# A change to a kernel

A Trainium2 kernel in Tile for eight cores. Each change is traced through the code before it is run; then its result is given, and at the end why.

## The kernel

This version passes the check below.

~~~python
import concourse.bass as bass
import concourse.tile as tile
from concourse import mybir
from concourse.masks import make_identity, make_upper_triangular
from concourse.kernels.custom_comms.mesh import tile_mesh_allgather_device
F32 = mybir.dt.float32
I32 = mybir.dt.int32
BF = mybir.dt.bfloat16
ACT = mybir.ActivationFunctionType
OP = mybir.AluOpType
D = 512
DI = 1024
NH = 16
HD = 64
DP = 2192
L = 1024
BLOCKS = [2, 2, 2, 2]
NB = len(BLOCKS)
NCH = max(BLOCKS)
BT = NCH * 128
EPS = 1e-5
LN2 = 0.6931471805599453
GROUPS = [list(range(8))]
def input_shard_spec():
    b = ("core_a", "core_b", "hbm")
    return {"L0_attn_x": (b, None, None), "L0_c": (b, None)}
def kernel(tc, ins, outs):
    nc = tc.nc
    out = outs[0]
    x_in = ins["L0_attn_x"]
    v, s, g, t = nc.vector, nc.scalar, nc.gpsimd, nc.tensor
    with (
        tc.sbuf_pool(name="const", bufs=1) as const,
        tc.sbuf_pool(name="work", bufs=2) as work,
        tc.sbuf_pool(name="small", bufs=2) as small,
        tc.psum_pool(name="psB", bufs=8) as psB,
        tc.tile_pool(name="dram", bufs=3, space=bass.MemoryType.DRAM) as dram,
    ):
        def B(shape=(128, 512), dt=F32):
            return psB.tile(list(shape), dt, name="B")
        def G2(shape, dt=BF):
            return work.tile(list(shape), dt, name="g2", bufs=8)
        def F2(shape, dt=BF):
            return work.tile(list(shape), dt, name="f2", bufs=6)
        def TH():
            return work.tile([128, 512], BF, name="th", bufs=4)
        cr4 = TH()[0:4, 0:128]
        nc.sync.dma_start(out=cr4, in_=ins["L0_c"][:, :].rearrange("o (k p) -> (o k) p", p=128))
        wm_view = ins["L0_wmod"][:, :].rearrange("(k p) n -> p k n", p=128)
        def load_wmod(i):
            w = work.tile([128, 4, 512], BF, name="raw", bufs=3)
            nc.sync.dma_start(out=w[:], in_=wm_view[:, :, i * 512:(i + 1) * 512])
            return w
        def load_x(c, name="xt"):
            xt = work.tile([128, D], BF, name=name, bufs=2 if name == "xt" else 1)
            nc.sync.dma_start(out=xt[:], in_=x_in[0, c * 128:(c + 1) * 128, :])
            return xt
        wm_pre = {1: load_wmod(1), 0: load_wmod(0)}
        x_pre = {c: load_x(c) for c in range(2)}
        vrow = TH()[0:40, 0:128]
        rows = ((0, ins["L0_attn_ln_w"][:, :].rearrange("l (k p) -> (l k) p", p=128)),
                (8, ins["L0_attn_ln_b"][:, :].rearrange("l (k p) -> (l k) p", p=128)),
                (16, ins["L0_attn_rms_w"][:, :].rearrange("l (k p) -> (l k) p", p=128)),
                (32, ins["L0_ffn_mu_r"][:].rearrange("(k p) -> k p", p=128)),
                (36, ins["L0_ffn_mu_k"][:].rearrange("(k p) -> k p", p=128)))
        for r0, ap in rows:
            nc.gpsimd.dma_start(out=vrow[r0:r0 + ap.shape[0]], in_=ap)
        rb = const.tile([128, 3, 2, NH], BF, name="rb")
        for i, n in enumerate(("dt_bias", "A_log", "D")):
            nc.gpsimd.dma_start(out=rb[:, i], in_=ins[f"L0_attn_{n}"][:, :].unsqueeze(0).to_broadcast([128, 2, NH]))
        wrow = TH()[0:18]
        nc.gpsimd.dma_start(out=wrow, in_=ins["L0_attn_conv_w"][:, :, :].rearrange("l (f p) q -> (l f) (p q)", p=128))
        crow = const.tile([128, 1152], BF, name="crow")
        v.memset(crow[:], 0.0)
        for l in range(2):
            nc.gpsimd.dma_start(out=crow[32 * l:32 * l + 1], in_=ins["L0_attn_conv_b"][l].unsqueeze(0))
        winT, woT = [], []
        for l in range(2):
            winT.append(const.tile([128, 4, DP], BF, name=f"winT{l}"))
            woT.append(const.tile([128, 8, D], BF, name=f"woT{l}"))
        wf = {n: const.tile([128, 4, D], BF, name=f"w{n}T") for n in "rkv"}
        nc.sync.dma_start_transpose(out=winT[0][:], in_=ins["L0_attn_in_proj_w"][0])
        nc.sync.dma_start_transpose(out=woT[0][:], in_=ins["L0_attn_out_proj_w"][0])
        def late_weights():
            nc.sync.dma_start_transpose(out=winT[1][:], in_=ins["L0_attn_in_proj_w"][1])
            nc.sync.dma_start_transpose(out=woT[1][:], in_=ins["L0_attn_out_proj_w"][1])
            for n in "krv":
                nc.sync.dma_start_transpose(out=wf[n][:], in_=ins[f"L0_ffn_W_{n}"][:, :])
        ident = const.tile([128, 128], BF, name="ident")
        make_identity(nc, ident[:])
        mhalf = const.tile([128, 1], F32, name="mhalf")
        v.memset(mhalf[:], -0.5)
        pc0 = B((128, 4), BF)
        t.transpose(pc0[:], cr4, ident[0:4, 0:4])
        cf = small.tile([128, 4], F32, name="cf")
        th0 = small.tile([128, 4], F32, name="cth")
        s.activation(th0[:], pc0[:], ACT.Tanh, scale=0.5)
        v.tensor_scalar(out=cf[:], in0=pc0[:], scalar1=0.5, scalar2=None, op0=OP.mult)
        csf = const.tile([128, 4], F32, name="csf")
        v.scalar_tensor_tensor(out=csf[:], in0=th0[:], scalar=1.0, in1=cf[:], op0=OP.add, op1=OP.mult)
        cs = const.tile([128, 3, 4], BF, name="cs")
        for i in range(3):
            v.tensor_copy(out=cs[:, i], in_=csf[:])
            if i < 2:
                v.tensor_tensor(out=csf[:], in0=csf[:], in1=cs[:, i], op=OP.subtract)
        def make_csb():
            res = []
            for i in range(3):
                pb = TH()
                v.tensor_copy(out=pb[:].rearrange("p (k m) -> p k m", k=4), in_=cs[:, i].unsqueeze(2).to_broadcast([128, 4, 128]))
                res.append(pb)
            return res
        csb = make_csb()
        def mod_row(i, csb):
            w = wm_pre.pop(i, None) or load_wmod(i)
            ps = B()
            for q in range(3):
                for k in range(4):
                    t.matmul(ps[:], csb[q][:, 128 * k:128 * k + 128], w[:, k, :], start=q + k == 0, stop=q + k == 5)
            return ps
        ca1 = const.tile([128, D], BF, name="ca1")
        v.tensor_scalar(out=ca1[:], in0=mod_row(1, csb)[:], scalar1=1.0, scalar2=None, op0=OP.add)
        sa = const.tile([128, D], BF, name="sa")
        v.tensor_copy(out=sa[:], in_=mod_row(0, csb)[:])
        pv0 = B((128, 40), BF)
        t.transpose(pv0[:], vrow, ident[0:40, 0:40])
        vcol = const.tile([128, 40], F32, name="vcol")
        v.tensor_copy(out=vcol[:], in_=pv0[:])
        lnw = [vcol[:, 0:4], vcol[:, 4:8]]
        lnb = [vcol[:, 8:12], vcol[:, 12:16]]
        rmsw = [vcol[:, 16:24], vcol[:, 24:32]]
        mur, muk = vcol[:, 32:36], vcol[:, 36:40]
        dtb, negA, diag, DI_ = [], [], [], []
        for l in range(2):
            dtb.append(rb[:, 0, l])
            na = const.tile([128, NH], F32, name=f"negA{l}")
            s.activation(na[:], rb[:, 1, l], ACT.Exp)
            v.tensor_scalar(out=na[:], in0=na[:], scalar1=-1.0, scalar2=None, op0=OP.mult)
            negA.append(na)
        U = const.tile([128, 128], F32, name="U")
        make_upper_triangular(nc, U[:], 1.0, True)
        ones = const.tile([128, 128], F32, name="ones")
        g.memset(ones[:], 1.0)
        Lt, Rt, C0t, C1t, Btt, Pt, Ft = [], [], [], [], [], [], []
        for i in range(3):
            lt = const.tile([99, NCH, 2, 128], BF, name=f"Lt{i}")
            if i == 0:
                g.memset(lt[:], 0.0)
                for q in range(2):
                    sl = lt[0:96, :, q, 64 * q:64 * q + 64]
                    g.affine_select(out=sl, in_=sl, compare_op=OP.is_ge, fill=-1e9, base=-32,
                                    pattern=[[0, NCH], [-1, 64]], channel_multiplier=1)
                g.memset(lt[0:32], 0.0)
                g.memset(lt[96:99], 1.0)
                for q, fill in enumerate((0.0, -1e9)):
                    sl = lt[96:99, :, :, 64 * q:64 * q + 64].rearrange("p c q s -> p (c q) s")
                    g.affine_select(out=sl, in_=sl, compare_op=OP.is_ge, fill=fill, base=1,
                                    pattern=[[0, 2 * NCH], [0, 64]], channel_multiplier=-1)
            else:
                g.tensor_copy(out=lt[:], in_=Lt[0][:])
            Lt.append(lt)
            c0 = const.tile([128, BT], BF, name=f"C0{i}")
            c1 = const.tile([128, BT], BF, name=f"C1{i}")
            g.memset(c0[64:128], 0.0)
            g.memset(c1[0:64], 0.0)
            C0t.append(c0)
            C1t.append(c1)
            Ft.append(const.tile([96, NCH, 128], BF, name=f"Ft{i}"))
        for i in range(2):
            rt = const.tile([99, NH, 128], BF, name=f"Rt{i}")
            if i == 0:
                g.memset(rt[:], 0.0)
                r2 = rt[0:96].rearrange("p h (q t) -> p (h q) t", q=2)
                g.affine_select(out=r2, in_=r2, compare_op=OP.not_equal, fill=1.0, base=-32,
                                pattern=[[0, 2 * NH], [-1, 64]], channel_multiplier=1)
                for p0 in (0, -16):
                    g.affine_select(out=rt[0:32], in_=rt[0:32], compare_op=OP.not_equal, fill=-1.0, base=p0,
                                    pattern=[[-1, NH], [0, 128]], channel_multiplier=1)
                g.memset(rt[96:99, :, 0:64], 1.0)
            else:
                g.tensor_copy(out=rt[:], in_=Rt[0][:])
            Rt.append(rt)
            bt = const.tile([128, 192], BF, name=f"Bt{i}")
            g.memset(bt[:], 0.0)
            Btt.append(bt)
            pt = const.tile([128, NCH, 4, 32], BF, name=f"Pt{i}")
            g.memset(pt[:], 0.0)
            Pt.append(pt)
        hot = []
        for l in range(2):
            o = const.tile([128, BT], BF, name=f"hot{l}")
            g.memset(o[:], 0.0)
            g.memset(o[32 * l:32 * l + 1], 1.0)
            hot.append(o)
        pw0 = B((128, 4, 18), BF)
        wr = wrow.rearrange("r (p q) -> r q p", q=4)
        for q in range(4):
            t.transpose(pw0[:, q, :], wr[:, q, :], ident[0:18, 0:18])
        cw = const.tile([128, 18, 4], BF, name="cw")
        v.tensor_scalar(out=cw[:], in0=pw0[:].rearrange("p q f -> p f q"), scalar1=0.5, scalar2=None, op0=OP.mult)
        def layer_consts(l, eng):
            cr = crow[32 * l:32 * l + 1]
            v.tensor_scalar(out=cr, in0=cr, scalar1=0.5, scalar2=None, op0=OP.mult)
            dg = const.tile([128, 36, 128], BF, name=f"diag{l}")
            wq = cw[:, 9 * l:9 * l + 9].rearrange("p f q -> p (f q)")
            for a in (32, 0, 8, 16, 24):
                b = min(a + 8, 36)
                eng.tensor_tensor(out=dg[:, a:b], in0=ident[:].unsqueeze(1).to_broadcast([128, b - a, 128]),
                                  in1=wq[:, a:b].unsqueeze(2).to_broadcast([128, b - a, 128]), op=OP.mult)
            diag.append(dg)
            di = const.tile([128, NH, 128], BF, name=f"DI{l}")
            for a in (0, 8):
                eng.tensor_tensor(out=di[:, a:a + 8], in0=ident[:].unsqueeze(1).to_broadcast([128, 8, 128]),
                                  in1=rb[:, 2, l, a:a + 8].unsqueeze(2).to_broadcast([128, 8, 128]), op=OP.mult)
            DI_.append(di)
        late = {}
        def late_mod():
            csb2 = make_csb()
            def gate(i, mul):
                ps = mod_row(i, csb2)
                sg = F2([128, D], F32)
                v.tensor_scalar(out=sg[:], in0=ps[:], scalar1=0.0, scalar2=2.0 * mul, op0=OP.is_ge, op1=OP.mult)
                v.tensor_scalar(out=sg[:], in0=sg[:], scalar1=-mul, scalar2=None, op0=OP.add)
                ab = F2([128, D], F32)
                s.activation(ab[:], ps[:], ACT.Abs)
                v.tensor_scalar(out=ab[:], in0=ab[:], scalar1=0.25, scalar2=None, op0=OP.max)
                o = const.tile([128, D], BF, name=f"gate{i}")
                v.tensor_tensor(out=o[:], in0=sg[:], in1=ab[:], op=OP.mult)
                return o
            late["ga"] = gate(2, 1.0)
            late["gb"] = gate(5, 0.5)
            ps = B()
            for j in range(8):
                if j % 4 == 0:
                    w = load_wmod(3 + j // 4)
                for k in range(4):
                    c0 = j % 4 * 128
                    t.matmul(ps[:, j:j + 1], w[:, k, c0:c0 + 128], cs[:, 0, k:k + 1], start=k == 0, stop=k == 3)
            sbc = const.tile([128, 8], F32, name="sbc")
            v.tensor_copy(out=sbc[:], in_=ps[:, 0:8])
            v.tensor_scalar(out=sbc[:, 4:8], in0=sbc[:, 4:8], scalar1=1.0, scalar2=None, op0=OP.add)
            late["sbc"] = sbc
        def fold_rms(l, eng):
            for k in range(8):
                eng.tensor_scalar(out=woT[l][:, k, :], in0=woT[l][:, k, :], scalar1=rmsw[l][:, k:k + 1], scalar2=None,
                                op0=OP.mult)
        def stats(src):
            st = small.tile([128, 6], F32, name="st", bufs=4)
            v.bn_stats(out=st[:], in_=src)
            mv = small.tile([128, 2], F32, name="mv", bufs=4)
            v.bn_aggr(out=mv[:], in_=st[:])
            rs = small.tile([128, 1], F32, name="rs", bufs=4)
            v.tensor_scalar(out=rs[:], in0=mv[:, 1:2], scalar1=EPS, scalar2=None, op0=OP.add)
            g.tensor_tensor(out=rs[:], in0=rs[:], in1=mhalf[:], op=OP.pow)
            return mv, rs
        def layernorm(src, dst):
            mv, rs = stats(src)
            v.tensor_scalar(out=dst, in0=src, scalar1=mv[:, 0:1], scalar2=rs[:], op0=OP.subtract, op1=OP.mult)
        hres = {}
        state = [[None, None], [None, None]]
        rawprev = [None, None]
        seq = [0]
        cseq = [0]
        def make_h0(c):
            hres[c] = work.tile([128, D], BF, name="h", bufs=6)
            xt = x_pre.pop(c, None) or load_x(c)
            mv, rs = stats(xt[:])
            h0 = F2([128, D], F32)
            v.scalar_tensor_tensor(out=h0[:], in0=xt[:], scalar=mv[:, 0:1], in1=ca1[:], op0=OP.subtract, op1=OP.mult)
            v.scalar_tensor_tensor(out=hres[c][:], in0=h0[:], scalar=rs[:], in1=sa[:], op0=OP.mult, op1=OP.add)
        def transposed(srcs, wcol, bcol, dst, off):
            n = len(srcs) * 128
            ps = B((128, 4, n), BF)
            for j, src in enumerate(srcs):
                for k in range(4):
                    t.transpose(ps[:, k, j * 128:(j + 1) * 128], src[:, k * 128:(k + 1) * 128], ident[:])
            for k in range(4):
                s.activation(dst[:, k, off:off + n], ps[:, k, :], ACT.Identity, scale=wcol[:, k:k + 1],
                             bias=bcol[:, k:k + 1])
        def mamba_head(l, b):
            W = winT[l]
            c_first = sum(BLOCKS[:b])
            nch = BLOCKS[b]
            bt_ = nch * 128
            bi = seq[0] % 3
            pi_ = seq[0] % 2
            seq[0] += 1
            hn = []
            for j in range(nch):
                c = c_first + j
                if l == 0:
                    make_h0(c)
                n = work.tile([128, D], BF, name="hn", bufs=2)
                layernorm(hres[c][:], n[:])
                hn.append(n)
            hT = work.tile([128, 4, bt_], BF, name="hT", bufs=3)
            transposed(hn, lnw[l], lnb[l], hT, 0)
            pdt = B((128, nch, NH))
            for j in range(nch):
                for k in range(4):
                    t.matmul(pdt[:, j, :], hT[:, k, j * 128:(j + 1) * 128], W[:, k, 2176:2192], start=k == 0, stop=k == 3)
            def sm(name):
                return small.tile([128, nch * NH], F32, name=name)
            def r3(ap):
                return ap.rearrange("p (c h) -> p c h", c=nch)
            X = sm("X")
            v.tensor_tensor(out=r3(X[:]), in0=pdt[:], in1=dtb[l].unsqueeze(1).to_broadcast([128, nch, NH]), op=OP.add)
            u = sm("u")
            v.scalar_tensor_tensor(out=u[:], in0=X[:], scalar=-1.0, in1=X[:], op0=OP.mult, op1=OP.min)
            s.activation(u[:], u[:], ACT.Exp)
            y0 = sm("y0")
            v.tensor_scalar(out=y0[:], in0=u[:], scalar1=-0.30685282, scalar2=1.0, op0=OP.mult, op1=OP.add)
            v.tensor_tensor(out=y0[:], in0=y0[:], in1=u[:], op=OP.mult)
            E0 = sm("E0")
            s.activation(E0[:], y0[:], ACT.Exp)
            den, num = sm("den"), sm("num")
            v.scalar_tensor_tensor(out=den[:], in0=u[:], scalar=1.0, in1=E0[:], op0=OP.add, op1=OP.add)
            v.scalar_tensor_tensor(out=num[:], in0=u[:], scalar=1.0, in1=E0[:], op0=OP.add, op1=OP.subtract)
            v.reciprocal(out=den[:], in_=den[:])
            v.tensor_tensor(out=num[:], in0=num[:], in1=den[:], op=OP.mult)
            v.scalar_tensor_tensor(out=y0[:], in0=num[:], scalar=2.0, in1=y0[:], op0=OP.mult, op1=OP.add)
            dt = sm("dt")
            v.scalar_tensor_tensor(out=dt[:], in0=X[:], scalar=0.0, in1=y0[:], op0=OP.max, op1=OP.add)
            a = sm("a")
            v.tensor_tensor(out=r3(a[:]), in0=r3(dt[:]), in1=negA[l][:].unsqueeze(1).to_broadcast([128, nch, NH]), op=OP.mult)
            ld = sm("ld")
            v.tensor_scalar(out=ld[:], in0=dt[:].bitcast(I32), scalar1=LN2 / 2 ** 23, scalar2=-(127 - 0.043) * LN2,
                            op0=OP.mult, op1=OP.add)
            E1 = sm("E0")
            s.activation(E1[:], ld[:], ACT.Exp)
            den, num = sm("den"), sm("num")
            v.tensor_tensor(out=den[:], in0=dt[:], in1=E1[:], op=OP.add)
            v.tensor_tensor(out=num[:], in0=dt[:], in1=E1[:], op=OP.subtract)
            v.reciprocal(out=den[:], in_=den[:])
            v.tensor_tensor(out=num[:], in0=num[:], in1=den[:], op=OP.mult)
            v.scalar_tensor_tensor(out=ld[:], in0=num[:], scalar=2.0, in1=ld[:], op0=OP.mult, op1=OP.add)
            pc = B((128, 2, nch, NH))
            t.matmul(pc[:, 0], U[:], r3(a[:]), start=True, stop=True)
            t.matmul(pc[:, 1], ones[:], r3(a[:]), start=True, stop=True)
            e = small.tile([128, nch, NH], F32, name="e", bufs=3)
            s.activation(e[:], pc[:, 0], ACT.Exp)
            dend = small.tile([128, nch, 8], F32, name="dend", bufs=3)
            s.activation(dend[0:64], pc[0:64, 1, :, 0:8], ACT.Exp)
            s.activation(dend[64:128], pc[64:128, 1, :, 8:16], ACT.Exp)
            cc = sm("cc")
            v.tensor_tensor(out=r3(cc[:]), in0=pc[:, 0], in1=r3(ld[:]), op=OP.subtract)
            P_ = Pt[pi_][:, 0:nch]
            v.tensor_copy(out=P_[:, :, 0, 0:NH], in_=r3(cc[:]))
            v.tensor_tensor(out=P_[:, :, 0, NH:32], in0=r3(cc[:]), in1=P_[:, :, 0, 0:NH], op=OP.subtract)
            v.tensor_copy(out=P_[:, :, 2, 0:NH], in_=pc[:, 0])
            v.tensor_tensor(out=P_[:, :, 2, NH:32], in0=pc[:, 0], in1=P_[:, :, 2, 0:NH], op=OP.subtract)
            wv = small.tile([128, nch, NH], F32, name="wv", bufs=3)
            v.tensor_tensor(out=wv[:], in0=pc[:, 1], in1=r3(cc[:]), op=OP.subtract)
            s.activation(wv[:], wv[:], ACT.Exp)
            pT = B((128, nch, 128), BF)
            for j in range(nch):
                t.transpose(pT[:, j, :], P_[:, j].rearrange("p q h -> p (q h)"), ident[:])
            Lc, Fc = Lt[bi], Ft[bi]
            v.tensor_copy(out=Lc[0:32, 0:nch], in_=pT[0:32].unsqueeze(2).to_broadcast([32, nch, 2, 128]))
            v.tensor_copy(out=Fc[64:96, 0:nch], in_=pT[64:96])
            return dict(W=W, hT=hT, bi=bi, e=e, dend=dend, wv=wv, c_first=c_first, nch=nch, bt_=bt_)
        def mamba_mid(l, ctx):
            W, hT, bi, nch, bt_ = ctx["W"], ctx["hT"], ctx["bi"], ctx["nch"], ctx["bt_"]
            raw = work.tile([128, 9, 3 + BT], BF, name="raw", bufs=3)
            if rawprev[l] is None:
                g.memset(raw[:, :, 0:3], 0.0)
            else:
                rp, o = rawprev[l]
                g.tensor_copy(out=raw[:, :, 0:3], in_=rp[:, :, o:o + 3])
            rawprev[l] = (raw, bt_)
            for f0 in (8, 0, 2, 4, 6):
                nf = 1 if f0 == 8 else 2
                ps = B((128, nf, bt_))
                for f in range(nf):
                    for k in range(4):
                        o = DI + (f0 + f) * 128
                        t.matmul(ps[:, f, :], W[:, k, o:o + 128], hT[:, k, :], start=k == 0, stop=k == 3)
                s.copy(out=raw[:, f0:f0 + nf, 3:3 + bt_], in_=ps[:])
            pb = B((128, bt_))
            t.matmul(pb[:], crow[:, 1024:1152], hot[l][:, 0:bt_], start=True, stop=False)
            for k in range(4):
                t.matmul(pb[:], diag[l][:, 32 + k, :], raw[:, 8, k:k + bt_], start=False, stop=k == 3)
            tb = work.tile([128, bt_], BF, name="tb", bufs=1)
            s.activation(tb[:], pb[:], ACT.Tanh)
            BC = work.tile([128, bt_], BF, name="BC", bufs=3)
            v.scalar_tensor_tensor(out=BC[:], in0=tb[:], scalar=1.0, in1=pb[:], op0=OP.add, op1=OP.mult)
            C0, C1 = C0t[bi], C1t[bi]
            nc.sync.dma_start(out=C0[0:64, 0:bt_], in_=BC[64:128])
            g.tensor_copy(out=C1[64:128, 0:bt_], in_=BC[64:128])
            ctx.update(raw=raw, BC=BC, C0=C0, C1=C1)
        def mamba_chunk(l, ctx, j):
                W, hT, e, dend, wv, raw, BC, C0, C1 = (ctx[n] for n in ("W", "hT", "e", "dend", "wv", "raw", "BC", "C0", "C1"))
                Lc, Fc = Lt[ctx["bi"]], Ft[ctx["bi"]]
                c = ctx["c_first"] + j
                ci = cseq[0] % 2
                cseq[0] += 1
                sl = slice(j * 128, (j + 1) * 128)
                Rc = Rt[ci]
                nc.sync.dma_start(out=Rc[96:98].rearrange("o h t -> o (h t)"), in_=Fc[64:96, j, :])
                xs = work.tile([128, NH, HD], BF, name="xs", bufs=3)
                xs2 = xs[:].rearrange("p h d -> p (h d)")
                for n in range(2):
                    px = B()
                    t.matmul(px[:], hot[l][:, 0:128], crow[:, n * 512:(n + 1) * 512], start=True, stop=False)
                    for f in range(4):
                        for k in range(4):
                            t.matmul(px[:, f * 128:(f + 1) * 128], raw[:, 4 * n + f, j * 128 + k:j * 128 + k + 128],
                                     diag[l][:, (4 * n + f) * 4 + k, :], start=False, stop=(k == 3 and f == 3))
                    tx = TH()
                    s.activation(tx[:], px[:], ACT.Tanh)
                    v.scalar_tensor_tensor(out=xs2[:, n * 512:(n + 1) * 512], in0=tx[:], scalar=1.0, in1=px[:], op0=OP.add, op1=OP.mult)
                pg = B((128, 128))
                t.matmul(pg[:], BC[:, sl], C0[:, sl], start=True, stop=True)
                G = work.tile([128, 128], BF, name="G")
                s.copy(out=G[:], in_=pg[:])
                M = []
                for n in range(2):
                    m = G2([128, 8, 128])
                    for q in range(2):
                        pe = B((128, 8, 64))
                        t.matmul(pe[:], Lc[:, j, q, :], Rc[:, 8 * n:8 * n + 8, 64 * q:64 * q + 64], start=True, stop=True)
                        s.activation(m[:, :, 64 * q:64 * q + 64], pe[:], ACT.Exp)
                    v.tensor_tensor(out=m[:], in0=m[:], in1=G[:].unsqueeze(1).to_broadcast([128, 8, 128]), op=OP.mult)
                    M.append(m)
                Sf, Sb = state[l]
                t1 = None
                if c > 0:
                    t1 = G2([128, NH, HD])
                    for n, Cn in enumerate((C0, C1)):
                        pi = B((128, 8, HD))
                        t.matmul(pi[:].rearrange("p h d -> p (h d)"), Cn[:, sl], Sb[:], start=True, stop=True)
                        v.tensor_tensor(out=t1[:, 8 * n:8 * n + 8], in0=pi[:],
                                        in1=e[:, j, 8 * n:8 * n + 8].unsqueeze(2).to_broadcast([128, 8, HD]), op=OP.mult)
                if c < 7:
                    xw = G2([128, NH, HD])
                    g.tensor_tensor(out=xw[:], in0=xs[:], in1=wv[:, j, :].unsqueeze(2).to_broadcast([128, NH, HD]), op=OP.mult)
                    pbt = B((128, 128), BF)
                    t.transpose(pbt[:], BC[:, sl], ident[:])
                    Bt = Btt[ci]
                    v.tensor_copy(out=Bt[:, 64:128], in_=pbt[:, 0:HD])
                    pst = B()
                    t.matmul(pst[:], Bt[:, 64:192], xw[:, 0:8, :].rearrange("p h d -> p (h d)"), start=True, stop=False)
                    t.matmul(pst[:], Bt[:, 0:128], xw[:, 8:16, :].rearrange("p h d -> p (h d)"), start=False, stop=True)
                    if c == 0:
                        Sf = const.tile([128, 512], F32, name=f"S{l}")
                        v.tensor_copy(out=Sf[:], in_=pst[:])
                    else:
                        g.tensor_tensor(out=Sf[:].rearrange("p (h d) -> p h d", h=8), in0=Sf[:].rearrange("p (h d) -> p h d", h=8),
                                        in1=dend[:, j, :].unsqueeze(2).to_broadcast([128, 8, HD]), op=OP.mult)
                        v.tensor_tensor(out=Sf[:], in0=Sf[:], in1=pst[:], op=OP.add)
                    Sb = work.tile([128, 512], BF, name="Sb", bufs=3)
                    s.copy(out=Sb[:], in_=Sf[:])
                    state[l] = [Sf, Sb]
                sz = work.tile([128, DI], BF, name="sz", bufs=2)
                for n in range(2):
                    pz = B()
                    for k in range(4):
                        t.matmul(pz[:], hT[:, k, sl], W[:, k, n * 512:(n + 1) * 512], start=k == 0, stop=k == 3)
                    tz = TH()
                    s.activation(tz[:], pz[:], ACT.Tanh, scale=0.5)
                    v.scalar_tensor_tensor(out=sz[:, n * 512:(n + 1) * 512], in0=tz[:], scalar=1.0, in1=pz[:], op0=OP.add, op1=OP.mult)
                for n in range(2):
                    py = B()
                    for h in range(8):
                        t.matmul(py[:, h * HD:(h + 1) * HD], DI_[l][:, 8 * n + h, :], xs[:, 8 * n + h, :], start=h == 0, stop=False)
                    if t1 is not None:
                        t.matmul(py[:], ident[:], t1[:, 8 * n:8 * n + 8, :].rearrange("p h d -> p (h d)"), start=False, stop=False)
                    for h in range(8):
                        t.matmul(py[:, h * HD:(h + 1) * HD], M[n][:, h, :], xs[:, 8 * n + h, :], start=False, stop=h == 7)
                    hs = slice(n * 512, (n + 1) * 512)
                    v.tensor_tensor(out=sz[:, hs], in0=py[:], in1=sz[:, hs], op=OP.mult)
                sq = G2([128, DI])
                ss = small.tile([128, 1], F32, name="ss", bufs=3)
                s.activation(sq[:], sz[:], ACT.Square, accum_out=ss[:])
                g.tensor_scalar(out=ss[:], in0=ss[:], scalar1=1.0 / DI, scalar2=4 * EPS, op0=OP.mult, op1=OP.add)
                g.tensor_tensor(out=ss[:], in0=ss[:], in1=mhalf[:], op=OP.pow)
                pyt = B((128, 8, 128), BF)
                for k in range(8):
                    t.transpose(pyt[:, k, :], sz[:, k * 128:(k + 1) * 128], ident[:])
                yT = G2([128, 8, 128])
                v.tensor_copy(out=yT[:], in_=pyt[:])
                po = B()
                for k in range(8):
                    t.matmul(po[:], yT[:, k, :], woT[l][:, k, :], start=k == 0, stop=k == 7)
                v.scalar_tensor_tensor(out=hres[c][:], in0=po[:], scalar=ss[:], in1=hres[c][:], op0=OP.mult, op1=OP.add)
        fprev = [None]
        def ffn(b):
            nch = BLOCKS[b]
            bt_ = nch * 128
            c_first = sum(BLOCKS[:b])
            hn, x1 = [], []
            for j in range(nch):
                c = c_first + j
                h = F2([128, D], F32)
                x1.append(h)
                g.tensor_tensor(out=h[:], in0=hres[c][:], in1=late["ga"][:], op=OP.mult)
                g.tensor_tensor(out=h[:], in0=h[:], in1=load_x(c, "xf")[:], op=OP.add)
                n = work.tile([128, D], BF, name="hn", bufs=2)
                layernorm(h[:], n[:])
                hn.append(n)
            fT = work.tile([128, 4, 2 + bt_], BF, name="fT")
            if fprev[0] is None:
                g.memset(fT[:, :, 0:2], 0.0)
            else:
                fp, o = fprev[0]
                g.tensor_copy(out=fT[:, :, 0:2], in_=fp[:, :, o:o + 2])
            fprev[0] = (fT, bt_)
            sbc = late["sbc"]
            transposed(hn, sbc[:, 4:8], sbc[:, 0:4], fT, 2)
            dl = F2([128, 4, bt_])
            g.tensor_tensor(out=dl[:], in0=fT[:, :, 2:2 + bt_], in1=fT[:, :, 1:1 + bt_], op=OP.subtract)
            mix = []
            for mu in (muk, mur):
                m = F2([128, 4, bt_])
                for k in range(4):
                    v.scalar_tensor_tensor(out=m[:, k, :], in0=dl[:, k, :], scalar=mu[:, k:k + 1], in1=fT[:, k, 1:1 + bt_],
                                           op0=OP.mult, op1=OP.add)
                mix.append(m)
            xk, xr = mix
            ka = F2([128, 4, bt_])
            for m2 in range(2):
                pk = B((128, 2, bt_))
                for mm in range(2):
                    for k in range(4):
                        o = (m2 * 2 + mm) * 128
                        t.matmul(pk[:, mm, :], wf["k"][:, k, o:o + 128], xk[:, k, :], start=k == 0, stop=k == 3)
                s.activation(ka[:, m2 * 2:m2 * 2 + 2, :], pk[:], ACT.Relu)
            g.tensor_tensor(out=ka[:], in0=ka[:], in1=ka[:], op=OP.mult)
            for j in range(nch):
                c = c_first + j
                sl = slice(j * 128, (j + 1) * 128)
                pr = B()
                for k in range(4):
                    t.matmul(pr[:], xr[:, k, sl], wf["r"][:, k, :], start=k == 0, stop=k == 3)
                tr = TH()
                s.activation(tr[:], pr[:], ACT.Tanh, scale=0.5)
                pv = B()
                for k in range(4):
                    t.matmul(pv[:], ka[:, k, sl], wf["v"][:, k, :], start=k == 0, stop=k == 3)
                rv = F2([128, D], F32)
                v.scalar_tensor_tensor(out=rv[:], in0=tr[:], scalar=1.0, in1=pv[:], op0=OP.add, op1=OP.mult)
                g.tensor_tensor(out=rv[:], in0=rv[:], in1=late["gb"][:], op=OP.mult)
                o = work.tile([128, D], BF, name="o")
                g.tensor_tensor(out=o[:], in0=rv[:], in1=x1[j][:], op=OP.add)
                allo = dram.tile([8, 128, D], BF, name="allo")
                tile_mesh_allgather_device(tc, allo[:], o[:], "R P F -> S R P F", replica_groups=GROUPS)
                nc.sync.dma_start(out=out[:, c * 128:(c + 1) * 128, :], in_=allo[:])
        H = {(0, 0): mamba_head(0, 0)}
        layer_consts(0, v)
        mamba_mid(0, H[0, 0])
        late_weights()
        for st in range(NB + 2):
            if 0 <= st - 2 < NB:
                ffn(st - 2)
            if 0 <= st - 1 < NB:
                H[1, st - 1] = mamba_head(1, st - 1)
            if st + 1 < NB:
                H[0, st + 1] = mamba_head(0, st + 1)
            if st == 0:
                fold_rms(0, v)
                layer_consts(1, g)
                fold_rms(1, g)
                late_mod()
            if 0 <= st - 1 < NB:
                mamba_mid(1, H[1, st - 1])
            for j in range(NCH):
                if 0 <= st - 1 < NB and j < BLOCKS[st - 1]:
                    mamba_chunk(1, H[1, st - 1], j)
                if st < NB and j < BLOCKS[st]:
                    mamba_chunk(0, H[0, st], j)
            if st + 1 < NB:
                mamba_mid(0, H[0, st + 1])
~~~

## The check

Each version is built for the chip and then run in the instruction-level simulator with its race detector on. The run must end, and the outputs must be finite and agree with the reference within bounds. A version can fail by a data race, a semaphore race, a deadlock, NaN or inf, wrong values, a read of memory that it has not written, or a refusal by the build. The simulator fills memory that was never written with NaN and refuses most reads of bytes that still belong to an earlier tile. Tile gives a tile its slot at its first write; tiles of one tag take their slots in the order in which the code first writes them, while other ready work may be reordered; a deadlock over slots is found when the kernel is built.

## Change 1, to the kernel above

~~~diff
--- before.py
+++ after.py
@@ -64,12 +64,12 @@
                 (32, ins["L0_ffn_mu_r"][:].rearrange("(k p) -> k p", p=128)),
                 (36, ins["L0_ffn_mu_k"][:].rearrange("(k p) -> k p", p=128)))
         for r0, ap in rows:
-            nc.gpsimd.dma_start(out=vrow[r0:r0 + ap.shape[0]], in_=ap)
+            nc.sync.dma_start(out=vrow[r0:r0 + ap.shape[0]], in_=ap)
         rb = const.tile([128, 3, 2, NH], BF, name="rb")
         for i, n in enumerate(("dt_bias", "A_log", "D")):
-            nc.gpsimd.dma_start(out=rb[:, i], in_=ins[f"L0_attn_{n}"][:, :].unsqueeze(0).to_broadcast([128, 2, NH]))
+            nc.scalar.dma_start(out=rb[:, i], in_=ins[f"L0_attn_{n}"][:, :].unsqueeze(0).to_broadcast([128, 2, NH]))
         wrow = TH()[0:18]
-        nc.gpsimd.dma_start(out=wrow, in_=ins["L0_attn_conv_w"][:, :, :].rearrange("l (f p) q -> (l f) (p q)", p=128))
+        nc.scalar.dma_start(out=wrow, in_=ins["L0_attn_conv_w"][:, :, :].rearrange("l (f p) q -> (l f) (p q)", p=128))
         crow = const.tile([128, 1152], BF, name="crow")
         v.memset(crow[:], 0.0)
         for l in range(2):
@@ -79,7 +79,8 @@
             winT.append(const.tile([128, 4, DP], BF, name=f"winT{l}"))
             woT.append(const.tile([128, 8, D], BF, name=f"woT{l}"))
         wf = {n: const.tile([128, 4, D], BF, name=f"w{n}T") for n in "rkv"}
-        nc.sync.dma_start_transpose(out=winT[0][:], in_=ins["L0_attn_in_proj_w"][0])
+        for a, b in ((2176, 2192), (1024, 1600), (1600, 2176), (0, 1024)):
+            nc.sync.dma_start_transpose(out=winT[0][:, :, a:b], in_=ins["L0_attn_in_proj_w"][0, a:b, :])
         nc.sync.dma_start_transpose(out=woT[0][:], in_=ins["L0_attn_out_proj_w"][0])
         def late_weights():
             nc.sync.dma_start_transpose(out=winT[1][:], in_=ins["L0_attn_in_proj_w"][1])
@@ -548,25 +549,25 @@
         H = {(0, 0): mamba_head(0, 0)}
         layer_consts(0, v)
         mamba_mid(0, H[0, 0])
-        late_weights()
+        fold_rms(0, v)
         for st in range(NB + 2):
-            if 0 <= st - 2 < NB:
-                ffn(st - 2)
             if 0 <= st - 1 < NB:
                 H[1, st - 1] = mamba_head(1, st - 1)
             if st + 1 < NB:
                 H[0, st + 1] = mamba_head(0, st + 1)
+            if 0 <= st - 1 < NB:
+                mamba_mid(1, H[1, st - 1])
+            for j in range(NCH):
+                if st < NB and j < BLOCKS[st]:
+                    mamba_chunk(0, H[0, st], j)
+                if 0 <= st - 1 < NB and j < BLOCKS[st - 1]:
+                    mamba_chunk(1, H[1, st - 1], j)
+            if st + 1 < NB:
+                mamba_mid(0, H[0, st + 1])
+            if 0 <= st - 2 < NB:
+                ffn(st - 2)
             if st == 0:
-                fold_rms(0, v)
+                late_weights()
                 layer_consts(1, g)
                 fold_rms(1, g)
                 late_mod()
-            if 0 <= st - 1 < NB:
-                mamba_mid(1, H[1, st - 1])
-            for j in range(NCH):
-                if 0 <= st - 1 < NB and j < BLOCKS[st - 1]:
-                    mamba_chunk(1, H[1, st - 1], j)
-                if st < NB and j < BLOCKS[st]:
-                    mamba_chunk(0, H[0, st], j)
-            if st + 1 < NB:
-                mamba_mid(0, H[0, st + 1])
~~~

### Trace

**1. The diff in order.**
- `vrow` loads: five DMAs move from `nc.gpsimd` to `nc.sync`. The tile has tag `th`, rows 0 to 39.
- `rb` loads (three) and the `wrow` load move to `nc.scalar`.
- `winT[0]` is filled by four transposes over rows (2176,2192), (1024,1600), (1600,2176), (0,1024) instead of one.
- `fold_rms(0, v)` moves ahead of the loop, and `late_weights()` moves into the end of `st == 0`.
- Loop body: `ffn(st - 2)` goes from first to after `mamba_mid(0, ...)`. The layer-0 chunk now precedes the layer-1 chunk. The `st == 0` block goes last. Tags touched by the new order include `h` (6), `f2` (6), `hn` (2), `xt` (2), `st`/`mv`/`rs` (4), `raw` (3), `th` (4), `g2` (8), `Sb` (3), `B` (8).

**2. Are the moved small loads legal and complete?** The row ranges are 0-8, 8-16, 16-32, 32-36 and 36-40, so all 40 rows that `t.transpose(pv0[:], vrow, ...)` reads are written. The Trainium skill's page "DMA: Bandwidth & Descriptors" states that a cast during DMA needs the GpSimd queue. The dtypes of these inputs are not printed. `x_in`, `L0_c` and `L0_wmod` already go into BF tiles from `nc.sync`, so a uniform 2-byte input set is consistent with the printed lines. That is a residual risk only.

**3. The split transpose.** The widths are 16, 576, 576 and 1024, which sum to 2192 with no gap. All are multiples of 16. Starts in bytes are 4352, 2048, 3200 and 0, each divisible by 32, and the k stride is 2192*2 = 4384 = 137*32. Those are the partition-multiple and alignment conditions of the same skill page. All transposes stay on the one `nc.sync` stream. The first reader, `W[:, k, 2176:2192]`, is covered by the first piece. Nothing wrong is seen here.

**4. Are the moved weight steps in time, and done once?** `fold_rms(0, v)` appears once, after the `woT[0]` transpose and before `mamba_chunk(0, ...)` reads it. `late_weights()` precedes `fold_rms(1, g)`. `winT[1]` is first read by `mamba_head(1, 0)` at st=1, `diag[1]` by `mamba_mid(1, ...)` at st=1, and `late["ga"]` by `ffn(0)` at st=2. All come later in the code. The list appends still give `diag[0]`, then `diag[1]`.

**5. Tag `raw`, 3 slots.** The order is now w1, w0, raw(0,0), raw(0,1), w2, w5, w3, w4, raw(1,0), raw(0,2), and so on. At `late_mod` raw(0,1) holds one slot, and the w tiles pass through the other two as their matmuls finish. At st=1, raw(0,1), raw(1,0) and raw(0,2) make three. At st=2, raw(1,1) takes the slot that raw(0,1) left after its halo copy and chunks. No shortage arises.

**6. Chunk swap.** `cseq` alternates `Rt` and `Btt`, and each chunk rewrites `Rc[96:98]` and `Bt[:, 64:128]` before reading them. `Sb`: one live tile per layer plus the new one is 3. The head order is unchanged, so `seq[0] % 3` gives bi 0,1,2,0,1,2,0,1 as before, and each set's chunks finish before its next writer. `mamba_head(1, st-1)` needs layer-0 chunks of the previous stage, which still precede it. The swap holds.

**7. Does tag `h` still suffice with `ffn` last?** `hres[c] = work.tile([128, D], BF, name="h", bufs=6)`. First writes: c=0,1 before the loop; c=2,3 at st=0; c=4,5 at st=1; c=6,7 at st=2 through `mamba_head(0, 3)`. The last reader of `hres[0]` is `g.tensor_tensor(out=h[:], in0=hres[c][:], in1=late["ga"][:], ...)` in `ffn(0)`, which is at st=2. Before the change `ffn(0)` stood ahead of `mamba_head(0, 3)`. Now it stands behind it. With six tiles live, `hres[6]` has no slot until that `ffn(0)` instruction has run.

**8. Can that instruction be pulled ahead?** Ready work may be reordered, so lateness in the code alone is not fatal. Its operands are ready: `late["ga"]` is from st=0, and `hres[0]` is final after the layer-1 chunks of st=1. Its output `h = F2([128, D], F32)`, called x1[0] here, is a tile of tag `f2`, whose first writes must follow code order. Ahead of it at st=2 are the `h0 = F2(...)` tiles of `make_h0(6)` and `make_h0(7)`. Six slots hold h0(6), h0(7), x1[0] and x1[1], so the count is fine. The question becomes whether h0(6) and h0(7) can both be written while `hres[6]` is not.

**9. h0(6).** It needs `xt` for c=6 and `mv` from `stats(xt[:])`. Earlier stats come from `mamba_head(1, 1)` on `hres[2]` and `hres[3]`, which are live and complete. So h0(6) is written. The following `v.scalar_tensor_tensor(out=hres[c][:], ...)` stalls for a slot.

**10. h0(7).** The head loop for nch=2 writes, in order: `make_h0(6)`, `layernorm(hres[6][:], n[:])`, `make_h0(7)`, `layernorm(hres[7][:], ...)`. Each calls `stats`, whose tiles share the tags `st`, `mv` and `rs`. The `st` first writes are therefore: st for xt6, st for hres[6], st for xt7, st for hres[7]. The second is `v.bn_stats(out=st[:], in_=src)` reading `hres[6]`, so it cannot run. The `st` of xt7 must come after it, and so must its `mv`. h0(7) reads `scalar=mv[:, 0:1]` of xt7, so h0(7) cannot be written.

**11. Closing the loop.** x1[0] waits for h0(7) by `f2` order. h0(7) waits for `mv` of xt7, which needs its `st`. That `st` waits for the `st` of hres[6] by tag order, and that one waits for the data of `hres[6]`. `hres[6]` waits for the slot of `hres[0]`, whose release needs x1[0]. Could another of the six `h` slots come free first? `hres[1]` needs x1[1], later in `f2` than x1[0]. `hres[2]` to `hres[5]` are read by `ffn(1)` and `ffn(2)`, later still. No exit exists. Four buffers in `st` do not help, because the obstacle is order and not count.

**12. Earlier stages.** At st=0 and st=1 only c=0 to 5 exist, so six slots are enough and no stall precedes this one. For `th` at `late_mod`, three `csb2` tiles fit in four slots and are freed by `mod_row(5, ...)`.

**13. Weighing.** The slot cycle at st=2 does not depend on timing: every schedule that keeps the first-write order of `f2` and `st` meets it, and the build, which assigns slots, should report it. The unseen dtypes behind the moved DMAs could produce a build refusal instead, but nothing printed supports it. The forecast is a deadlock over the slots of `h`, found while the kernel is built.

Verdict before the run: it deadlocks (chance of passing: 4 in 100).

### Result

The version deadlocked.

~~~text
concourse.bass_interp.DeadlockException: Deadlock detected!
Tile xf_3089 (needed by I-3090, InstDMACopy from kernel.py::56) is waiting for a slot of tag 'xf' (without tag= or offset=, a tile's tag is its name) of pool 'work' (bufs=1); all of that tag's slots are held by xf_3075.
Tile h_2176 (needed by I-2188, InstTensorScalarPtr from kernel.py::271) is waiting for a slot of tag 'h' (without tag= or offset=, a tile's tag is its name) of pool 'work' (bufs=6); all of that tag's slots are held by h_1193, h_1215, h_288, h_308, h_483, h_505.
If the tiles on a line above must be live at the same time, raise bufs= for their tag or give some of them another tag.
Core 0, ins I-2191, InstBNStats from kernel.py::250 deadlocked waiting for instruction I-2188, InstTensorScalarPtr from kernel.py::271 to complete in instruction I-2191
Core 0, ins I-2193, InstBNStatsAggregate from kernel.py::252 deadlocked waiting for instruction I-2191, InstBNStats from kernel.py::250 to complete in instruction I-2193
Core 0, ins I-2195, InstTensorScalarPtr from kernel.py::254 deadlocked waiting for instruction I-2193, InstBNStatsAggregate from kernel.py::252 to complete in instruction I-2195
Core 0, ins I-2196, InstTensorTensor from kernel.py::255 deadlocked waiting for instruction I-2195, InstTensorScalarPtr from kernel.py::254 to complete in instruction I-2196
Core 0, ins I-2197, InstTensorScalarPtr from kernel.py::259 deadlocked waiting for instruction I-2196, InstTensorTensor from kernel.py::255 to complete in instruction I-2197
Core 0, ins I-2197, InstTensorScalarPtr from kernel.py::259 deadlocked waiting for instruction I-2193, InstBNStatsAggregate from kernel.py::252 to complete in instruction I-2197
Core 0, ins I-2197, InstTensorScalarPtr from kernel.py::259 deadlocked waiting for instruction I-2188, InstTensorScalarPtr from kernel.py::271 to complete in instruction I-2197
[cut]
~~~

## Trying a fix

Steps 7 to 11 found this. h_2176 is hres[6], I-2191 the bn_stats on it, and the six named h tiles are hres[0] to hres[5]; xf_3089 is likely only a follower. The repair puts ffn(0) ahead of mamba_head(0, 3), still behind the chunks, without more SBUF.

~~~diff
--- before.py
+++ after.py
@@ -554,6 +554,4 @@
             if 0 <= st - 1 < NB:
                 H[1, st - 1] = mamba_head(1, st - 1)
-            if st + 1 < NB:
-                H[0, st + 1] = mamba_head(0, st + 1)
             if 0 <= st - 1 < NB:
                 mamba_mid(1, H[1, st - 1])
@@ -563,8 +561,9 @@
                 if 0 <= st - 1 < NB and j < BLOCKS[st - 1]:
                     mamba_chunk(1, H[1, st - 1], j)
-            if st + 1 < NB:
-                mamba_mid(0, H[0, st + 1])
             if 0 <= st - 2 < NB:
                 ffn(st - 2)
+            if st + 1 < NB:
+                H[0, st + 1] = mamba_head(0, st + 1)
+                mamba_mid(0, H[0, st + 1])
             if st == 0:
                 late_weights()
~~~

ffn(0) now reads hres[0] and hres[1] before hres[6] is first written, so six h slots suffice. Head order and seq stay; raw peaks at three, f2 at six, Sb at three, and no buffer grows. The remaining risk is a race or wrong value from the split transposes or moved loads that the deadlock hid; nothing printed points to one. Chance of passing: 88 in 100.

The patched version passed the check.

The pass confirms that the slot cycle is gone and that the split transposes and moved loads hold in the simulator; the patched version was not run on a chip. The patch cures the fault for the check. It gives up the place of `mamba_head(0, st + 1)` ahead of the chunks, in every stage. Putting `ffn(st - 2)` between the two heads would break the same cycle, at the cost of its late place; not run.

## Why change 1 failed

The deciding rule is the stated Tile rule that tiles of one tag are first written in the order of the code, so a reader that must write a tile of its own cannot always run ahead of its place. In the passing kernel `ffn(0)` stood ahead of `mamba_head(0, 3)`: the two oldest `h` tiles had their last reads before chunks 6 and 7 asked for slots.

On a chip. The build stops while the instructions are being ordered, so no program exists and nothing reaches a chip.

The trace in hindsight. The forecast was right. Steps 7 to 11 decided it: step 7 counted the live `h` tiles, and step 10 found that `st` order, not slot count, holds back the `h0` of chunk 7. The `f2` link of step 11 is in none of the printed lines of the message; it follows from the code, and the pass of the patched version agrees with it. The `xf` wait went unmentioned, but it is a consequence: the add that would free that tile also writes x1[0]. The doubt about dtypes in step 2 is settled for the check, and the split transpose that step 3 accepted holds there too, since the patched version keeps both and passes.

To carry over. When a block holding a tile's last read is moved behind the block that allocates the next tile of that tag, count the live tiles against `bufs`, then check whether the first-write order of the other tags the reader shares lets it run ahead.
